# A change to a kernel

A Trainium2 kernel in raw Bass. Each change is traced through the code before it is run; then its result is given, and at the end why.

## The inputs

The reference program's inputs, by name, type and shape:

~~~text
x: float32 [64, 64, 256]
ctx_2048: float32 [64, 64, 256]
L0_xattn_ln_w: float32 [256]
L0_xattn_ln_b: float32 [256]
L0_xattn_wq: float32 [2048, 256]
L0_xattn_wq_scale: float32 []
L0_xattn_q_in_scale: float32 [256]
L0_xattn_wqx: float32 [2048, 256]
L0_xattn_wqx_scale: float32 []
L0_xattn_qx_in_scale: float32 [256]
L0_xattn_wk: float32 [1024, 256]
L0_xattn_wk_scale: float32 []
L0_xattn_k_in_scale: float32 [256]
L0_xattn_wv: float32 [1024, 256]
L0_xattn_wv_scale: float32 []
L0_xattn_v_in_scale: float32 [256]
L0_xattn_w_kv_x: float32 [2048, 256]
L0_xattn_qln_w: float32 [128]
L0_xattn_qln_b: float32 [128]
L0_xattn_kln_w: float32 [128]
L0_xattn_kln_b: float32 [128]
L0_xattn_qxln_w: float32 [128]
L0_xattn_qxln_b: float32 [128]
L0_xattn_kxln_w: float32 [128]
L0_xattn_kxln_b: float32 [128]
L0_xattn_wproj: float32 [256, 4096]
L0_xattn_proj_w_scale: float32 []
L0_xattn_proj_in_scale: float32 []
L0_xattn_proj_smooth: float32 [4096]
L0_ffn_gate_w: float32 [8, 256]
L0_ffn_w1: float32 [8, 256, 176]
L0_ffn_w3: float32 [8, 256, 176]
L0_ffn_w2: float32 [8, 176, 256]
L0_ffn_sw1: float32 [256, 352]
L0_ffn_sw3: float32 [256, 352]
L0_ffn_sw2: float32 [352, 256]
~~~

## The kernel

This version passes the check below. Parts that the changes do not touch are left out, as marked.

~~~python
from contextlib import ExitStack
import concourse.bass as bass
from concourse import mybir
F32 = mybir.dt.float32
F16 = mybir.dt.float16
BF16 = mybir.dt.bfloat16
U16 = mybir.dt.uint16
ALU = mybir.AluOpType
ACT = mybir.ActivationFunctionType
AX = mybir.AxisListType
RMAX = bass.bass_isa.ReduceOp.max
P = 128
# ... lines 13 to 15 left out
E, I, SI = 8, 176, 352
NE = E + SI // I
FI = NE * I
NU = -(-FI // 256)
NB = -(-FI // 512)
BLK = 512
# ... lines 22 to 31 left out
V_SMOOTH, V_WS, V_PW, V_PI = 20, 52, 56, 57
# ... lines 33 to 37 left out
UNITS = {(0, "late"): 0, (1, "early"): 1, (1, "mid"): 2, (1, "late"): 3, (2, "early"): 4, (2, "mid"): 5, (3, "early"): 6}
def back(t, j, d):
    return t + (j - d) // 4, (j - d) % 4
def bass_xattn_moe(nc, x, cond, wqT, wkT, wvT, wqxT, wkvT, wprojT, w1T, w3T, w2, gateT, vecs, out):
    es = ExitStack()
    with es:
        def sb(name, shape, dt=F32):
            return es.enter_context(nc.sbuf_tensor(name, shape, dt))
        def sem(name):
            return es.enter_context(nc.semaphore(name))
# ... lines 48 to 52 left out
        w_gate = sb("w_gate", [P, KC, E])
        vec = sb("vec", [P, NV])
        ident = sb("ident", [P, P])
        ident16 = sb("ident16", [P, P], BF16)
        expert_rows = sb("expert_rows", [P, 2 * NU * P], BF16)
        tri = sb("tri", [P, E, E])
# ... lines 59 to 64 left out
        absmax = sb("absmax", [P, NA + 2 * NB, KC])
        rowmax = sb("rowmax", [P, NA + 2 * NB])
        peak = sb("peak", [P, NA + 2 * NB])
        factor = sb("factor", [P, NA + 2 * NB, KC])
# ... lines 69 to 72 left out
        half_up = sb("half_up", [P, NB])
        both_up = sb("both_up", [P, NB])
# ... lines 75 to 112 left out
        g_col = sb("g_col", [P, 8])
        g_sh = sb("g_sh", [P, E])
        g_ex = sb("g_ex", [P, E])
        g_sc = sb("g_sc", [P, E])
        g_gt = sb("g_gt", [P, E, E])
        g_eq = sb("g_eq", [P, E, E])
        g_rank = sb("g_rank", [P, E])
        g_sel = sb("g_sel", [P, E])
        comb = sb("comb", [P, E])
        rest = sb("rest", [P, E])
        comb3 = sb("comb3", [P, 4, 32], BF16)
        combT = sb("combT", [P, P], BF16)
# ... lines 125 to 129 left out
        bank = [es.enter_context(nc.psum_tensor(f"bank{i}", [P, 512], F32)) for i in range(8)]
        P_BANK, T_BANK, S_BANK, V_BANK, H_BANK, Y_BANK = (0, 1), (2, 3), 4, 5, 6, 7
# ... lines 132 to 150 left out
        xn_transposed, gate_done, comb_transposed = sem("xn_transposed"), sem("gate_done"), sem("comb_transposed")
        spread_done, up_done, down_done = sem("spread_done"), sem("up_done"), sem("down_done")
        zT_ready, condT_ready, raw_ready, v_ready = sem("zT_ready"), sem("condT_ready"), sem("raw_ready"), sem("v_ready")
        qkT_ready, exp_done, pT_ready, cat_scaled = sem("qkT_ready"), sem("exp_done"), sem("pT_ready"), sem("cat_scaled")
        xnT_ready, gexp_done, combT_ready = sem("xnT_ready"), sem("gate_exp_done"), sem("combT_ready")
        combs_ready, tanh_done = sem("combs_ready"), sem("tanh_done")
        ln1_step, xqkv_step, xx_step = sem("ln1_step"), sem("xqkv_step"), sem("xx_step")
        stats_done, xhat_ready, soft_step, quant_step = sem("stats_done"), sem("xhat_ready"), sem("soft_step"), sem("quant_step")
        o_added, ln2_step, parts_step, gate_step = sem("o_added"), sem("ln2_step"), sem("parts_step"), sem("gate_step")
        gated, out_ready, comb3_ready = sem("gated"), sem("out_ready"), sem("comb3_ready")
        ln1_pow, ln2_pow, rstd_step, p_ready = sem("ln1_pow"), sem("ln2_pow"), sem("rstd_step"), sem("p_ready")
        x1_kept, act_ready = sem("x1_kept"), sem("act_ready")
        def after(eng, s, per, t, k):
            if not isinstance(t, int):
                eng.wait_ge(s, per * t + k)
            elif per * t + k > 0:
                eng.wait_ge(s, min(per * t + k, per * TILES))
# ... lines 168 to 170 left out
        def has(t, j=0):
            return not isinstance(t, int) or 0 <= 4 * t + j < QUADS
        def ffn(t):
            return not isinstance(t, int) or 0 <= t < TILES
# ... lines 175 to 190 left out
        for w, src in enumerate((w1T, w3T)):
            for b in range(NB):
# ... lines 193 to 196 left out
            _, n, _, ty, d = items[k]
            if ty is not None:
                return [(w_attn[:, d, part, c, :], 0, BLK)]
            w, b = d
            return [(w_up[:, 2 * b + u, part, w, c, 0:min(256, n - 256 * u)], 256 * u, min(256, n - 256 * u))
                    for u in range(2) if n > 256 * u]
# ... lines 203 to 208 stand in the diff
            sp.dma_start(vec[:, :], vecs).then_inc(s_vec, 16)
            for k in range(NI):
                if k >= 3:
                    sp.wait_ge(low_done, k - 2)
                sp.dma_start(staged(k), items[k][0].rearrange("(c p) n -> p c n", p=P)).then_inc(s_stage[k % 3], 16)
                if k == 2:
# ... lines 215 to 254 left out
        def _(pool):
# ... lines 256 to 261 left out
            for m in (ident, ident16):
# ... lines 263 to 265 left out
            made(pool.memset(tri[:, :, :], 1.0))
            made(pool.affine_select(out=tri[:, :, :], in_=tri[:, :, :], compare_op=ALU.is_ge, fill=0.0, base=-1,
                                    pattern=[[1, E], [-1, E]], channel_multiplier=0))
            made(pool.memset(comb3[:, :, :], 0.0))
            made(pool.memset(comb3[:, 0, E:NE], 0.5))
# ... lines 271 to 282 left out
            def power(s, dst, src, per, t, k):
                pool.tensor_scalar(dst, src, 1.0, EPS, ALU.mult, ALU.add).then_inc(s, 1)
                after(pool, s, per, t, k + 1)
                pool.tensor_tensor(dst, dst, minus_half[:, 0:1], ALU.pow).then_inc(s, 1)
            def step(t, j):
                def weigh(place):
                    u, f = UNITS.get((j, place)), t - 2
                    if u is None or not ffn(f):
                        return
                    after(pool, gated, 14, f, 2 * u + 2)
                    after(pool, combs_ready, NB, f, u // 2 + 1)
# ... lines 294 to 297 left out
                    pool.tensor_tensor(act_ff[:, u % 2, :, :], gu[:, :, :], combs[:, 2 * u:2 * u + 2, :],
                                       ALU.mult).then_inc(act_ready, 1)
                if ffn(t - 1) and j == 3:
# ... lines 301 to 303 left out
                if has(t, j):
# ... lines 305 to 307 left out
                    t2, j2 = back(t, j, 2)
                    after(pool, xhat_ready, 12, t2, 3 * j2 + 3)
                    k = 7 * j
                    pool.tensor_tensor(st_a[:, :], stats[:, b, :, 2], stats[:, b, :, 5], ALU.add).then_inc(rstd_step, 1)
                    pool.tensor_tensor(st_b[:, :], me, mo, ALU.subtract).then_inc(rstd_step, 1)
                    after(pool, rstd_step, 28, t, k + 1)
                    pool.tensor_tensor(st_a[:, :], st_a[:, :], eps_head[:, j, :], ALU.add).then_inc(rstd_step, 1)
                    after(pool, rstd_step, 28, t, k + 2)
                    pool.tensor_tensor(st_b[:, :], st_b[:, :], st_b[:, :], ALU.mult).then_inc(rstd_step, 1)
                    after_apart(pool, rstd_step, 28, t, k + 4)
                    pool.tensor_scalar(st_b[:, :], st_b[:, :], P / 4.0, 0.0, ALU.mult, ALU.add).then_inc(rstd_step, 1)
                    after(pool, rstd_step, 28, t, k + 5)
                    pool.tensor_tensor(st_a[:, :], st_a[:, :], st_b[:, :], ALU.add).then_inc(rstd_step, 1)
                    after(pool, rstd_step, 28, t, k + 6)
                    pool.tensor_tensor(rstd[:, b, :], st_a[:, :], minus_half[:, :], ALU.pow).then_inc(rstd_step, 1)
                t1, j1 = back(t, j, 1)
                if has(t1, j1):
                    after(pool, exp_done, 4, t1, j1 + 1)
                    after(pool, soft_step, 16, t1, 4 * j1 + 4)
                    t2, j2 = back(t, j, 2)
                    after(pool, p_transposed, 4, t2, j2 + 1)
                    pool.tensor_tensor(probs[:, :, :].rearrange("p g (b t) -> p (g b) t", b=2), ex[:, :, :],
                                       rinv[:, :].unsqueeze(2).broadcast_to([P, 8, 64]), ALU.mult).then_inc(p_ready, 1)
                weigh("mid")
                weigh("late")
# ... lines 333 to 338 left out
                if ffn(t - 1) and j == 3:
# ... lines 340 to 344 left out
        def _(act):
            act.wait_ge(pad_zeroed, 2)
            for k in range(NI):
                act.wait_ge(fac_step, 3 * k + 3)
                for c in range(KC):
                    for dst, c0, n in parts(k, 0, c):
                        last = act.activation(dst, staged(k)[:, c, c0:c0 + n], ACT.Copy, scale=factor[:, k, c:c + 1])
                last.then_inc(high_done, 1)
            for q in range(8):
                act.wait_ge(s_wp[q % 2], 16 * (q // 2 + 1))
                act.activation(w_proj[:, 4 * q:4 * q + 4, :].rearrange("p c n -> p (c n)"), stage[q % 2],
                               ACT.Copy).then_inc(wproj_cast, 1)
# ... lines 357 to 359 left out
            def step(t, j):
                b = j % 2
                t1, j1 = back(t, j, 1)
                t2, j2 = back(t, j, 2)
                cross1 = j1 >= 2
                def evac_T(blk):
                    ln = (V_KXLN if cross1 else V_KLN) if blk == 0 else (V_QXLN if cross1 else V_QLN)
                    after(act, qk_transposed, 12, t1, 3 * j1 + blk + 1)
                    if blk == 0:
                        after(act, scores_done, 4, t2, j2 + 1)
                    tb = T_BANK[blk % 2]
                    act.activation(qkT[:, 4 * blk:4 * blk + 4, :].rearrange("p a b -> p (a b)"), bank[tb][:, :],
                                   ACT.Identity, scale=ln_scale[:, (ln - V_QLN) // 2:(ln - V_QLN) // 2 + 1],
                                   bias=vec[:, ln + 1:ln + 2]).then_inc(qkT_ready, 1)
                def evac_raw(blk):
                    after(act, proj_done, 16, t, 4 * j + blk + 1)
                    after(act, qk_transposed, 12, t2, 3 * j2 + blk + 1)
                    act.activation(raw[:, b, 4 * blk:4 * blk + 4, :].rearrange("p a b -> p (a b)"),
                                   bank[P_BANK[blk % 2]][:, :], ACT.Copy).then_inc(raw_ready, 1)
                def scale_cat(half):
                    if not has(t2, j2):
                        return
                    after(act, pv_done, 8, t2, 2 * j2 + half + 1)
                    t3, j3 = back(t, j, 3)
                    after(act, quant_step, 20, t3, 5 * j3 + 5)
                    for i in range(4):
                        lc = 4 * half + i
                        last = act.activation(cat[:, lc, :], bank[V_BANK][:, i * P:i * P + P], ACT.Copy,
                                              scale=inv_smooth[:, 8 * j2 + lc:8 * j2 + lc + 1])
                    last.then_inc(cat_scaled, 1)
                def tanh(place):
                    u, f = UNITS.get((j, place)), t - 2
                    if u is None or not ffn(f):
                        return
                    after(act, up_done, NU, f, u + 1)
                    after(act, gated, 14, f, 2 * u)
                    act.activation(th[:, :, :].rearrange("p c n -> p (c n)"), bank[H_BANK][:, 0:256], ACT.Tanh,
                                   scale=half_up[:, u // 2:u // 2 + 1]).then_inc(tanh_done, 1)
                if has(t1, j1):
# ... lines 399 to 402 left out
                if has(t1, j1):
                    evac_T(2)
                if has(t, j):
                    evac_raw(1)
                tanh("early")
                if ffn(t - 1) and j == 3:
                    after(act, xn_transposed, 1, t - 1, 1)
                    after(act, gate_done, 1, t - 2, 1)
# ... lines 411 to 420 stand in the diff
                    after(act, xqkv_step, 6, t, 1)
                    for c in range(KC):
                        last = act.activation(zT[:, c, :], bank[T_BANK[0]][:, c * P:c * P + P], ACT.Identity,
                                              scale=vec[:, V_LNW + c:V_LNW + c + 1], bias=vec[:, V_LNB + c:V_LNB + c + 1])
                    last.then_inc(zT_ready, 1)
                if has(t, j):
                    evac_raw(2)
                if has(t2, j2):
                    after(act, p_transposed, 4, t2, j2 + 1)
                    t3, j3 = back(t, j, 3)
                    after(act, pv_done, 8, t3, 2 * j3 + 2)
                    tb = bank[T_BANK[1]][:, :].rearrange("p (g n) -> p g n", g=4)
                    act.activation(pT[0:64, :, 0, :], tb[0:64], ACT.Copy)
                    act.activation(pT[64:128, :, 1, :], tb[64:128], ACT.Copy).then_inc(pT_ready, 1)
                if has(t1, j1):
                    after(act, soft_step, 16, t1, 4 * j1 + 2)
                    after(act, p_ready, 4, t2, j2 + 1)
                    act.activation(ex[:, :, :], shifted[:, :, :], ACT.Exp, scale=SCALE).then_inc(exp_done, 1)
                if has(t, j):
# ... lines 440 to 442 left out
                    act.activation(vals[:, j, :], bank[P_BANK[1]][:, :], ACT.Copy, scale=sc).then_inc(v_ready, 1)
                if has(t) and j == 0:
                    after(act, c_transposed, 1, t, 1)
                    after(act, proj_done, 16, t - 1, 16)
                    act.activation(condT[:, :, :].rearrange("p c n -> p (c n)"), bank[T_BANK[0]][:, 0:H],
                                   ACT.Copy).then_inc(condT_ready, 1)
                def spread_out(q):
                    if q == 0:
                        after(act, act_ready, NU, t - 3, NU)
# ... lines 452 to 472 stand in the diff
            dve.memset(w_up[:, NU - 1, :, :, :, :], 0.0).then_inc(pad_zeroed, 1)
            dve.memset(w_down[96:128, 2 * NU - 1, :], 0.0).then_inc(pad_zeroed, 1)
            dve.wait_ge(s_vec, 16)
            dve.wait_ge(pad_zeroed, 2)
            def measure(k):
# ... lines 478 to 481 left out
                if centred:
                    w8 = w.rearrange("p c (h d) -> p (c h) d", d=P)
                    n = 3 * sum(items[i][2] for i in range(k))
                    dve.tensor_reduce(hs, w8, AX.X, ALU.add).then_inc(prep_centred, 1)
                    dve.wait_ge(prep_centred, n + 1)
                    dve.tensor_scalar(hs, hs, -1.0 / P, None, ALU.mult).then_inc(prep_centred, 1)
                    dve.wait_ge(prep_centred, n + 2)
                    dve.tensor_tensor(w8, w8, hs.unsqueeze(2).broadcast_to([P, 8, P]), ALU.add).then_inc(prep_centred, 1)
                    dve.wait_ge(prep_centred, n + 3)
                dve.tensor_reduce(absmax[:, k, :], w, AX.X, ALU.max, apply_absolute_value=True).then_inc(prep_max, 1)
                dve.wait_ge(prep_max, k + 1)
                if ty is not None:
                    dve.tensor_tensor(absmax[:, k, :], absmax[:, k, :], vec[:, V_IN + 2 * ty:V_IN + 2 * ty + 2],
                                      ALU.mult).then_inc(prep_scaled, 1)
                    dve.wait_ge(prep_scaled, k + 1)
                dve.tensor_reduce(rowmax[:, k:k + 1], absmax[:, k, :], AX.X, ALU.max,
                                  apply_absolute_value=True).then_inc(peak_step, 1)
            def split(k):
                _, n, centred, ty, _ = items[k]
                dve.wait_ge(factor_ready, k + 1)
                dve.tensor_scalar(peak[:, k:k + 1], peak[:, k:k + 1], 1e-30, 1.0 / TOP, ALU.max, ALU.mult).then_inc(fac_step, 1)
                dve.wait_ge(fac_step, 3 * k + 1)
                dve.reciprocal(rowmax[:, k:k + 1], peak[:, k:k + 1]).then_inc(fac_step, 1)
# ... lines 505 to 507 left out
                else:
                    dve.tensor_scalar(factor[:, k, :], vec[:, V_IN + 2 * ty:V_IN + 2 * ty + 2], rowmax[:, k:k + 1],
                                      None, ALU.mult).then_inc(fac_step, 1)
                dve.wait_ge(fac_step, 3 * k + 3)
            def low(k):
                dve.wait_ge(high_done, k + 1)
                for c in range(KC):
                    his = parts(k, 0, c)
                    for (dst, c0, n), (hi, _, _) in zip(parts(k, 1, c), his):
                        last = dve.scalar_tensor_tensor(dst, staged(k)[:, c, c0:c0 + n], factor[:, k, c:c + 1], hi,
                                                        ALU.mult, ALU.subtract)
                last.then_inc(low_done, 1)
# ... lines 520 to 526 left out
            for c in range(KC):
                w8 = w_kv[:, c, 0:1024].rearrange("p (h d) -> p h d", d=P)
                dve.tensor_reduce(headsum[:, c, :], w8, AX.X, ALU.add).then_inc(tab_step, 1)
            dve.wait_ge(tab_step, 2)
            dve.tensor_scalar(headsum[:, :, :], headsum[:, :, :], -1.0 / P, None, ALU.mult).then_inc(tab_step, 1)
            dve.wait_ge(tab_step, 3)
            for c in range(KC):
                w8 = w_kv[:, c, 0:1024].rearrange("p (h d) -> p h d", d=P)
                dve.tensor_tensor(w8, w8, headsum[:, c, :].unsqueeze(2).broadcast_to([P, 8, P]), ALU.add)\
                   .then_inc(tab_step, 1)
            for ty, (a, n) in enumerate(((0, 4), (4, 2), (6, 2), (8, 4))):
                last = dve.tensor_scalar(sigma[:, a:a + n], peak[:, a:a + n], vec[:, V_WS + ty:V_WS + ty + 1], None, ALU.mult)
            last.then_inc(tab_step, 1)
            dve.wait_ge(tab_step, 6)
            dve.reciprocal(isig[:, :], sigma[:, :]).then_inc(tab_step, 1)
            dve.wait_ge(tab_step, 7)
            dve.scalar_tensor_tensor(eps_blk[:, :], isig[:, :], P * EPS, isig[:, :], ALU.mult, ALU.mult).then_inc(tab_step, 1)
            dve.wait_ge(tab_step, 8)
            dve.wait_ge(const_step, 18)
            for j in range(4):
                if j < 2:
                    dve.tensor_copy(eps_head[:, j, 0:4], eps_blk[:, 4 + j:5 + j].broadcast_to([P, 4]))
                for h in range(2):
                    k = 2 * (j % 2) + h + (8 if j >= 2 else 0)
                    last = dve.tensor_copy(eps_head[:, j, 4 + 4 * h:8 + 4 * h], eps_blk[:, k:k + 1].broadcast_to([P, 4]))
            last.then_inc(tab_step, 1)
            dve.reciprocal(inv_in[:, :], vec[:, V_IN:V_IN + 8])
            dve.reciprocal(inv_smooth[:, :], vec[:, V_SMOOTH:V_SMOOTH + 32])
            dve.tensor_scalar(ln_scale[:, :], vec[:, V_QLN:V_QLN + 8:2], float(P) ** 0.5, None, ALU.mult).then_inc(tab_step, 1)
            dve.tensor_tensor(out_scale[:, :], vec[:, V_PW:V_PW + 1], vec[:, V_PI:V_PI + 1], ALU.mult).then_inc(tab_step, 1)
            dve.tensor_scalar(half_up[:, :], peak[:, NA:NA + NB], 0.5, None, ALU.mult).then_inc(tab_step, 1)
            dve.tensor_tensor(both_up[:, :], peak[:, NA:NA + NB], peak[:, NA + NB:NA + 2 * NB], ALU.mult).then_inc(tab_step, 1)
# ... lines 559 to 563 left out
            def quantise(s, t, src, mask, dst, per, k, wait_dst):
# ... lines 565 to 569 left out
                def magic():
                    after(dve, s, per, t, k + 2)
                    dve.tensor_scalar(mask, mask, FP8_MIN_NORMAL, ROUND3, ALU.max, ALU.mult).then_inc(s, 1)
                def push():
                    after(dve, s, per, t, k + 3)
                    dve.tensor_tensor(src, src, mask, ALU.add).then_inc(s, 1)
                def pull():
                    after(dve, s, per, t, k + 4)
                    wait_dst()
                    dve.tensor_tensor(dst, src, mask, ALU.subtract).then_inc(s, 1)
                return clip, binade, magic, push, pull
            def step(t, j):
                b = j % 2
                t1, j1 = back(t, j, 1)
                t2, j2 = back(t, j, 2)
# ... lines 585 to 595 left out
                def head_stats(blk):
# ... lines 597 to 599 left out
                    if blk == 0:
                        after(dve, rstd_step, 28, t2, 7 * j2 + 7)
                    for h in range(4 * blk, 4 * blk + 4):
                        last = dve.bn_stats(stats[:, b, h, :], raw[:, b, h, :])
                    if blk == 2:
                        last.then_inc(stats_done, 1)
                def normalise(blk):
# ... lines 607 to 611 left out
                    dve.tensor_tensor(r, r, rstd[:, b, 4 * blk:4 * blk + 4].unsqueeze(2).broadcast_to([P, 4, P]),
                                      ALU.mult).then_inc(xhat_ready, 1)
                f = t - 1
                routing = ffn(f) and j == 3
                lg = bank[H_BANK][:, 256:256 + E]
                sc_f = g_sc[:, :].unsqueeze(1).broadcast_to([P, E, E])
                sc_e = g_sc[:, :].unsqueeze(2).broadcast_to([P, E, E])
                sc = bank[S_BANK][:, :].rearrange("p (g t) -> p g t", t=64)
                def gate_unit(place):
                    u, fu = UNITS.get((j, place)), t - 2
                    if u is None or not ffn(fu):
                        return
                    after(dve, tanh_done, NU, fu, u + 1)
                    if u == 0:
                        after(dve, act_ready, NU, fu - 1, NU)
                    else:
                        after(dve, act_ready, NU, fu, u)
                    dve.scalar_tensor_tensor(gu[:, :, :].rearrange(flat), th[:, :, :].rearrange(flat), 1.0,
                                             bank[H_BANK][:, 0:256], ALU.add, ALU.mult).then_inc(gated, 1)
                    after(dve, gated, 14, fu, 2 * u + 1)
                    dve.tensor_tensor(gu[:, :, :].rearrange(flat), gu[:, :, :].rearrange(flat),
                                      bank[H_BANK][:, 256:512], ALU.mult).then_inc(gated, 1)
                def scaled_input(ty):
                    for c in range(KC):
                        last = dve.tensor_scalar(xs[:, ty, c, :], zT[:, c, :], inv_in[:, 2 * ty + c:2 * ty + c + 1], None, ALU.mult)
                    return last
                xclip = xbinade = xmagic = xpush = xpull = nothing
                if has(t + 1) and j == 2:
                    whole = "p a b c -> p (a b c)"
                    xclip, xbinade, xmagic, xpush, xpull = quantise(
                        xqkv_step, t + 1, xs[:, 0:3].rearrange(whole), xm[:, 0:3].rearrange(whole),
                        xq[:, 0:3].rearrange(whole), 6, 1, lambda: after(dve, proj_done, 16, t, 8))
                if has(t) and j == 0:
# ... lines 645 to 653 stand in the diff
                if has(t + 1) and j == 2:
                    after(dve, ln1_pow, 4, t + 1, 4)
                    after(dve, z_transposed, 1, t, 1)
                    dve.tensor_scalar(zln[:, :], yln[:, :], ln_mv[:, 0:1], ln_r[:, :], ALU.subtract, ALU.mult).then_inc(ln1_step, 1)
                binade()
                if routing:
# ... lines 660 to 666 stand in the diff
                push()
# ... lines 668 to 678 stand in the diff
                    dve.tensor_copy(xnp[:, 0, :, :], xnT[:, :, :]).then_inc(parts_step, 1)
# ... lines 680 to 685 stand in the diff
                if has(t1, j1):
                    after(dve, soft_step, 16, t1, 4 * j1 + 1)
                    after(dve, exp_done, 4, t2, j2 + 1)
                    dve.tensor_tensor(shifted[:, :, :], sc, smax[:, :].unsqueeze(2).broadcast_to([P, 8, 64]),
                                      ALU.subtract).then_inc(soft_step, 1)
                if has(t + 1) and j == 0:
# ... lines 692 to 695 left out
                if has(t) and j == 0:
                    after(dve, zT_ready, 1, t, 1)
                    scaled_input(TX).then_inc(xx_step, 1)
                if has(t + 1) and j == 2:
                    after(dve, zT_ready, 1, t + 1, 1)
                    for ty in (TQ, TK, TV):
                        last = scaled_input(ty)
                    last.then_inc(xqkv_step, 1)
                if routing:
                    after(dve, gate_done, 1, f, 1)
                    dve.tensor_reduce(g_col[:, 0:1], lg, AX.X, ALU.max).then_inc(gate_step, 1)
                if has(t1, j1):
                    after(dve, exp_done, 4, t1, j1 + 1)
                    after(dve, p_ready, 4, t2, j2 + 1)
                    dve.tensor_reduce(rsum[:, :], ex[:, :, :], AX.X, ALU.add).then_inc(soft_step, 1)
                if routing:
                    after(dve, gate_step, 17, f, 1)
                    dve.tensor_scalar(g_sh[:, :], lg, g_col[:, 0:1], None, ALU.subtract).then_inc(gate_step, 1)
# ... lines 714 to 718 left out
                if has(t1, j1):
                    after(dve, soft_step, 16, t1, 4 * j1 + 3)
                    dve.reciprocal(rinv[:, :], rsum[:, :]).then_inc(soft_step, 1)
                xbinade()
                gate_unit("mid")
# ... lines 724 to 728 left out
                if routing:
                    after(dve, gexp_done, 1, f, 1)
                    dve.tensor_reduce(g_col[:, 1:2], g_ex[:, :], AX.X, ALU.add).then_inc(gate_step, 1)
                if ffn(t - 2) and j == 3:
# ... lines 733 to 735 left out
                    dve.tensor_tensor(yout[:, :], bank[Y_BANK][:, 0:H], x1keep[:, :], ALU.add).then_inc(out_ready, 1)
                if routing:
                    after(dve, gate_step, 17, f, 3)
                    dve.reciprocal(g_col[:, 2:3], g_col[:, 1:2]).then_inc(gate_step, 1)
                    after(dve, gate_step, 17, f, 4)
                    dve.tensor_scalar(g_sc[:, :], g_ex[:, :], g_col[:, 2:3], None, ALU.mult).then_inc(gate_step, 1)
                xpull()
                if has(t3, j3):
# ... lines 744 to 749 left out
                        after(dve, x1_kept, 1, t3 - 1, 1)
                    dst = x1 if j3 == 3 else xres
                    dve.scalar_tensor_tensor(dst[:, :], bank[S_BANK][:, 0:H], out_scale[:, :], xres[:, :],
                                             ALU.mult, ALU.add).then_inc(o_added, 1)
                gate_unit("late")
                if ffn(f) and j == 2:
# ... lines 756 to 788 stand in the diff
            pe.wait_ge(const_step, 18)
            pe.wait_ge(tab_step, 13)
            pe.wait_ge(low_done, NI)
            pe.wait_ge(high_done, NI)
            pe.wait_ge(wproj_cast, 8)
            pe.wait_ge(s_wd, 32)
            pe.wait_ge(s_wg, 16)
            def transposes(dst, src, n):
                for i in range(n):
                    last = nc.tensor.transpose(bank[dst][:, i * P:i * P + P], src(i), ident[:, :])
                return last
            def step(t, j):
                b = j % 2
                t1, j1 = back(t, j, 1)
                t2, j2 = back(t, j, 2)
                t3, j3 = back(t, j, 3)
                cross = j >= 2
                def transpose_qk(blk):
                    after(pe, xhat_ready, 12, t1, 3 * j1 + blk + 1)
                    if blk == 0:
                        after(pe, qkT_ready, 12, t2, 3 * j2 + 3)
                        if has(t + 1) and j == 3:
# ... lines 811 to 816 stand in the diff
                        after(pe, pT_ready, 4, t3, j3 + 1)
                    else:
                        after(pe, qkT_ready, 12, t1, 3 * j1 + 1)
                    tb = bank[T_BANK[blk % 2]]
                    by_head = tb[:, :].rearrange("p (g b h s) -> p g h b s", g=2, b=2, h=2)
                    for i in range(4):
                        dst = tb[:, i * P:i * P + P] if blk == 0 else by_head[:, i // 2, i % 2]
                        last = nc.tensor.transpose(dst, raw[:, 1 - b, 4 * blk + i, :], ident[:, :])
                    last.then_inc(qk_transposed, 1)
                def project(blk):
                    if blk == 0:
                        after(pe, raw_ready, 12, t1, 3 * j1 + 3)
                        if j == 0:
                            after(pe, xqkv_step, 6, t, 6)
                        if j == 2:
                            after(pe, condT_ready, 1, t, 1)
                            after(pe, xx_step, 6, t, 6)
                    elif blk == 1:
                        after(pe, v_ready, 4, t1, j1 + 1)
                    else:
                        after(pe, raw_ready, 12, t, 3 * j + blk - 1)
                    dst = bank[P_BANK[blk % 2]][:, :]
                    if cross and blk in (0, 3):
                        c0 = (1024 if blk == 3 else 0) + 512 * (j % 2)
                        for c in range(KC):
                            last = nc.tensor.matmul(dst, condT[:, c, :], w_kv[:, c, c0:c0 + BLK],
                                                    start=(c == 0), stop=(c == KC - 1))
                    else:
# ... lines 845 to 848 left out
                        for c in range(KC):
                            for part in range(2):
                                last = nc.tensor.matmul(dst, xq[:, ty, c, :], w_attn[:, w, part, c, :],
                                                        start=(c == 0 and part == 0), stop=(c == KC - 1 and part == 1))
                    last.then_inc(proj_done, 1)
                def values(half):
                    if half == 0:
                        after(pe, pT_ready, 4, t2, j2 + 1)
                        after(pe, v_ready, 4, t2, j2 + 1)
                        after(pe, cat_scaled, 8, t3, 2 * j3 + 2)
                    else:
                        after(pe, cat_scaled, 8, t2, 2 * j2 + 1)
                    for i in range(2):
                        g = 2 * half + i
                        last = nc.tensor.matmul(bank[V_BANK][:, 256 * i:256 * i + 256], vals[:, j2, g * P:g * P + P],
                                                pT[:, g, :, :].rearrange("p b (h s) -> p h b s", h=2),
                                                start=True, stop=True)
                    last.then_inc(pv_done, 1)
# ... lines 867 to 873 stand in the diff
                    for w in range(2):
                        for ch in range(2):
                            dst = bank[H_BANK][:, 256 * w + P * ch:256 * w + P * ch + P]
                            n = 0
                            for c in range(KC):
                                for wp, xp in ((0, 0), (0, 1), (1, 0)):
                                    last = nc.tensor.matmul(dst, w_up[:, u, wp, w, c, P * ch:P * ch + P], xnp[:, xp, c, :],
                                                            start=(n == 0), stop=(n == 5))
                                    n += 1
                    last.then_inc(up_done, 1)
                def down(u):
# ... lines 885 to 904 stand in the diff
                    u = UNITS.get((j, place))
                    if ffn(t - 2) and u is not None:
                        up(u)
                        if u > 0:
                            down(u - 1)
                if has(t1, j1):
# ... lines 911 to 913 left out
                    project(0)
                if has(t1, j1):
                    transpose_qk(2)
                if has(t, j):
                    project(1)
                feed("early")
                if ffn(t - 1) and j == 3:
# ... lines 921 to 930 stand in the diff
                    transposes(T_BANK[0], lambda i: zln[:, i * P:i * P + P], 2).then_inc(z_transposed, 1)
                if has(t, j):
                    project(2)
                if has(t1, j1):
                    after(pe, qkT_ready, 12, t1, 3 * j1 + 3)
                    t4, j4 = back(t, j, 4)
                    after(pe, o_added, 4, t4, j4 + 1)
                    for g in range(4):
                        for bt in range(2):
                            last = nc.tensor.matmul(bank[S_BANK][:, P * g + 64 * bt:P * g + 64 * bt + 64],
                                                    qkT[:, 4 + 2 * g + bt, :],
                                                    qkT[:, g, 64 * bt:64 * bt + 64], start=True, stop=True)
                    last.then_inc(scores_done, 1)
                if has(t2, j2):
                    after(pe, p_ready, 4, t2, j2 + 1)
                    after(pe, qkT_ready, 12, t1, 3 * j1 + 2)
                    transposes(T_BANK[1], lambda i: probs[:, i, :], 4).then_inc(p_transposed, 1)
                if has(t, j):
                    project(3)
                if has(t) and j == 0:
                    after(pe, c_in, 16, t, 16)
                    after(pe, qkT_ready, 12, t1, 3 * j1 + 3)
                    transposes(T_BANK[0], lambda i: cin[:, i * P:i * P + P], 2).then_inc(c_transposed, 1)
                if ffn(t - 1) and j == 3:
                    after(pe, xnT_ready, 1, t - 1, 1)
                    after(pe, gated, 14, t - 2, 14)
                    for c in range(KC):
# ... lines 958 to 969 stand in the diff
                    for i in range(8):
# ... lines 971 to 984 stand in the diff
    import concourse.bacc as bacc
    from concourse.bass_utils import run_bass_kernel_spmd
    pre = "L0_xattn_"
    ff = "L0_ffn_"
    a = {k: np.asarray(v) for k, v in a.items()}
    def turned(w):
        return np.ascontiguousarray(w.T)
    def inner(w, s):
        return np.ascontiguousarray(np.concatenate([np.transpose(w, (1, 0, 2)).reshape(H, E * I), s], axis=1))
    def column(v):
        return v.reshape(-1, P).T
    def spread(v):
        return np.broadcast_to(v.reshape(1, 1), (P, 1))
# ... lines 998 to 1000 left out
    vecs = np.ascontiguousarray(np.concatenate([column(a[pre + n]) for n in names] + [spread(a[pre + n]) for n in scalars],
                                               axis=1))
    arrays = {
# ... lines 1004 to 1007 left out
        "w2": np.ascontiguousarray(np.concatenate([a[ff + "w2"].reshape(E * I, H), a[ff + "sw2"]], axis=0)),
# ... lines 1009 to 1016 left out
~~~

## The check

Each version is built for the chip and then run in the instruction-level simulator with its race detector on. The run must end, and the outputs must be finite and agree with the reference within bounds. A version can fail by a data race, a semaphore race, a deadlock, NaN or inf, wrong values, a read of memory that it has not written, or a refusal by the build. The simulator fills memory that was never written with NaN and refuses most reads of bytes that still belong to an earlier tile. The race detector takes semaphore waits and drains, with what follows from them, as order. Queue order serves between TensorE's matmuls and transposes, except in the row-tile case below; on another engine it does not order a compute instruction's write after an earlier compute instruction's read, whatever the distance. It also counts as data races, when nothing orders them, two engines on one PSUM bank and 32-partition quadrant, reads included; two matmuls from different row tiles of one tiling mode into one bank and quadrant; and two Pool instructions in which different Q7 cores both read or both write the same 16 partitions, the cores being counted from each operand's start partition. A wait on an engine's compute instruction covers its earlier compute instructions. Most reads of SBUF or PSUM bytes last written under another tensor's name are refused, padding included.

## Change 1, to the kernel above

~~~diff
--- before.py
+++ after.py
@@ -203,6 +203,8 @@
         def staged(k):
             n = items[k][1]
             return stage[k % 3][:, 0:KC * n].rearrange("p (c n) -> p c n", c=KC)
+        def spread_to(q, a, b):
+            return bank[Y_BANK if q == 0 else T_BANK[0]][:, P * a:P * b]
         block = es.enter_context(nc.Block())
         @block.sync
         def _(sp):
@@ -411,10 +413,6 @@
                     after(act, parts_step, 2, t - 2, 2)
                     act.activation(xnT[:, :, :].rearrange("p c n -> p (c n)"), bank[T_BANK[0]][:, 0:H],
                                    ACT.Copy).then_inc(xnT_ready, 1)
-                if ffn(t - 2) and j == 0:
-                    after(act, comb_transposed, 1, t - 2, 1)
-                    after(act, spread_done, NB, t - 3, NB)
-                    act.activation(combT[:, :], bank[H_BANK][:, 384:448].bitcast(BF16), ACT.Copy).then_inc(combT_ready, 1)
                 if has(t + 1) and j == 2:
                     after(act, z_transposed, 1, t + 1, 1)
                     after(act, xx_step, 6, t, 1)
@@ -452,21 +450,26 @@
                     n = min(4, 2 * NU - 4 * q)
                     after(act, spread_done, NB, t - 2, q + 1)
                     act.activation(combs[:, 4 * q:4 * q + n, :].rearrange("p c n -> p (c n)"),
-                                   bank[(H_BANK, Y_BANK)[q % 2]][:, 0:n * P], ACT.Copy,
+                                   spread_to(q, 0, n), ACT.Copy,
                                    scale=both_up[:, q:q + 1]).then_inc(combs_ready, 1)
+                if ffn(t - 2) and j == 0:
+                    after(act, comb_transposed, 1, t - 2, 1)
+                    after(act, spread_done, NB, t - 3, NB)
+                    act.activation(combT[:, :], bank[H_BANK][:, 384:448].bitcast(BF16), ACT.Copy).then_inc(combT_ready, 1)
+                scale_cat(0)
+                tanh("mid")
                 if ffn(t - 2) and j == 0:
                     spread_out(0)
                     spread_out(1)
-                tanh("mid")
-                scale_cat(0)
-                if ffn(t - 2) and j == 0:
-                    spread_out(2)
-                    spread_out(3)
                 if ffn(t - 1) and j == 3:
                     after(act, gate_step, 17, t - 1, 2)
                     act.activation(g_ex[:, :], g_sh[:, :], ACT.Exp).then_inc(gexp_done, 1)
+                if ffn(t - 2) and j == 1:
+                    spread_out(2)
+                if ffn(t - 2) and j == 2:
+                    spread_out(3)
+                scale_cat(1)
                 tanh("late")
-                scale_cat(1)
             run(act, step)
         @block.vector
         def _(dve):
@@ -645,9 +648,66 @@
                     xclip, xbinade, xmagic, xpush, xpull = quantise(
                         xx_step, t, xs[:, 3].rearrange(flat), xm[:, 3].rearrange(flat),
                         xq[:, 3].rearrange(flat), 6, 1, lambda: after(dve, proj_done, 16, t - 1, 16))
+                due = ffn(t - 2) and j == 0
+                def rank_greater():
+                    if due:
+                        after(dve, gate_step, 17, t - 2, 5)
+                        dve.tensor_tensor(g_gt[:, :, :], sc_f, sc_e, ALU.is_gt).then_inc(gate_step, 1)
+                def rank_equal():
+                    if due:
+                        dve.tensor_tensor(g_eq[:, :, :], sc_f, sc_e, ALU.is_equal).then_inc(gate_step, 1)
+                def rank_before():
+                    if due:
+                        after(dve, gate_step, 17, t - 2, 7)
+                        dve.tensor_tensor(g_eq[:, :, :], g_eq[:, :, :], tri[:, :, :], ALU.mult).then_inc(gate_step, 1)
+                def rank_ahead():
+                    if due:
+                        after(dve, gate_step, 17, t - 2, 8)
+                        dve.tensor_tensor(g_gt[:, :, :], g_gt[:, :, :], g_eq[:, :, :], ALU.add).then_inc(gate_step, 1)
+                def rank_sum():
+                    if due:
+                        after(dve, gate_step, 17, t - 2, 9)
+                        dve.tensor_reduce(g_rank[:, :], g_gt[:, :, :], AX.X, ALU.add).then_inc(gate_step, 1)
+                def select():
+                    if due:
+                        after(dve, gate_step, 17, t - 2, 10)
+                        dve.scalar_tensor_tensor(g_sel[:, :], g_rank[:, :], 1.5, g_sc[:, :], ALU.is_lt,
+                                                 ALU.mult).then_inc(gate_step, 1)
+                def select_sum():
+                    if due:
+                        after(dve, gate_step, 17, t - 2, 11)
+                        dve.tensor_reduce(g_col[:, 3:4], g_sel[:, :], AX.X, ALU.add).then_inc(gate_step, 1)
+                def select_inverse():
+                    if due:
+                        after(dve, gate_step, 17, t - 2, 12)
+                        dve.reciprocal(g_col[:, 4:5], g_col[:, 3:4]).then_inc(gate_step, 1)
+                def weights():
+                    if due:
+                        after(dve, gate_step, 17, t - 2, 13)
+                        dve.tensor_scalar(comb[:, :], g_sel[:, :], g_col[:, 4:5], 0.5, ALU.mult, ALU.mult).then_inc(gate_step, 1)
+                def weights_high():
+                    if due:
+                        after(dve, gate_step, 17, t - 2, 14)
+                        after(dve, comb_transposed, 1, t - 3, 1)
+                        dve.tensor_copy(comb3[:, 0, 0:E], comb[:, :]).then_inc(gate_step, 1)
+                def weights_rest():
+                    if due:
+                        after(dve, gate_step, 17, t - 2, 15)
+                        dve.tensor_tensor(rest[:, :], comb[:, :], comb3[:, 0, 0:E], ALU.subtract).then_inc(gate_step, 1)
+                def weights_middle():
+                    if due:
+                        after(dve, gate_step, 17, t - 2, 16)
+                        dve.tensor_copy(comb3[:, 1, 0:E], rest[:, :]).then_inc(gate_step, 1)
+                def weights_low():
+                    if due:
+                        after(dve, gate_step, 17, t - 2, 17)
+                        dve.tensor_tensor(comb3[:, 2, 0:E], rest[:, :], comb3[:, 1, 0:E], ALU.subtract).then_inc(comb3_ready, 1)
+                rank_greater()
+                rank_equal()
                 if has(t3, j3):
                     after(dve, cat_scaled, 8, t3, 2 * j3 + 2)
                 clip()
+                rank_before()
                 if has(t + 1) and j == 1:
                     after(dve, ln1_pow, 4, t + 1, 2)
                     dve.tensor_scalar(yln[:, :], xin[:, :], ln_mv[:, 0:1], ln_r[:, :], ALU.subtract, ALU.mult).then_inc(ln1_step, 1)
@@ -660,7 +720,9 @@
                     after(dve, ln2_pow, 2, f, 2)
                     after(dve, xn_transposed, 1, f - 1, 1)
                     dve.tensor_scalar(xn[:, :], x1[:, :], f_mv[:, 0:1], f_r[:, :], ALU.subtract, ALU.mult).then_inc(ln2_step, 1)
+                rank_ahead()
                 magic()
+                rank_sum()
                 if has(t + 1) and j == 1:
                     after(dve, ln1_step, 6, t + 1, 3)
                     dve.bn_stats(ln_stat[:, :], yln[:, :]).then_inc(ln1_step, 1)
@@ -668,11 +730,18 @@
                 if has(t + 1) and j == 1:
                     after_apart(dve, ln1_step, 6, t + 1, 4)
                     dve.bn_aggr(ln_mv[:, :], ln_stat[:, :]).then_inc(ln1_step, 1)
+                select()
                 pull()
+                select_sum()
                 head_stats(0)
+                select_inverse()
+                weights()
                 head_stats(1)
+                weights_high()
                 gate_unit("early")
+                weights_rest()
                 head_stats(2)
+                weights_middle()
                 if routing:
                     after(dve, xnT_ready, 1, f, 1)
                     after(dve, up_done, NU, f - 1, NU)
@@ -680,6 +749,7 @@
                 if has(t1, j1):
                     after(dve, scores_done, 4, t1, j1 + 1)
                     dve.tensor_reduce(smax[:, :], sc, AX.X, ALU.max).then_inc(soft_step, 1)
+                weights_low()
                 if routing:
                     after(dve, parts_step, 2, f, 1)
                     dve.tensor_tensor(xnp[:, 1, :, :], xnT[:, :, :], xnp[:, 0, :, :], ALU.subtract).then_inc(parts_step, 1)
@@ -756,33 +826,6 @@
                     after(dve, o_added, 4, f, 4)
                     after(dve, ln2_pow, 2, f - 1, 1)
                     norm_stats(ln2_step, 3, f, 0, x1, f_stat, f_mv)
-                if routing:
-                    after(dve, gate_step, 17, f, 5)
-                    dve.tensor_tensor(g_gt[:, :, :], sc_f, sc_e, ALU.is_gt).then_inc(gate_step, 1)
-                    dve.tensor_tensor(g_eq[:, :, :], sc_f, sc_e, ALU.is_equal).then_inc(gate_step, 1)
-                    after(dve, gate_step, 17, f, 7)
-                    dve.tensor_tensor(g_eq[:, :, :], g_eq[:, :, :], tri[:, :, :], ALU.mult).then_inc(gate_step, 1)
-                    after(dve, gate_step, 17, f, 8)
-                    dve.tensor_tensor(g_gt[:, :, :], g_gt[:, :, :], g_eq[:, :, :], ALU.add).then_inc(gate_step, 1)
-                    after(dve, gate_step, 17, f, 9)
-                    dve.tensor_reduce(g_rank[:, :], g_gt[:, :, :], AX.X, ALU.add).then_inc(gate_step, 1)
-                    after(dve, gate_step, 17, f, 10)
-                    dve.scalar_tensor_tensor(g_sel[:, :], g_rank[:, :], 1.5, g_sc[:, :], ALU.is_lt, ALU.mult).then_inc(gate_step, 1)
-                    after(dve, gate_step, 17, f, 11)
-                    dve.tensor_reduce(g_col[:, 3:4], g_sel[:, :], AX.X, ALU.add).then_inc(gate_step, 1)
-                    after(dve, gate_step, 17, f, 12)
-                    dve.reciprocal(g_col[:, 4:5], g_col[:, 3:4]).then_inc(gate_step, 1)
-                    after(dve, gate_step, 17, f, 13)
-                    dve.tensor_scalar(comb[:, :], g_sel[:, :], g_col[:, 4:5], 0.5, ALU.mult, ALU.mult).then_inc(gate_step, 1)
-                    after(dve, gate_step, 17, f, 14)
-                    after(dve, comb_transposed, 1, f - 1, 1)
-                    dve.tensor_copy(comb3[:, 0, 0:E], comb[:, :]).then_inc(gate_step, 1)
-                    after(dve, gate_step, 17, f, 15)
-                    dve.tensor_tensor(rest[:, :], comb[:, :], comb3[:, 0, 0:E], ALU.subtract).then_inc(gate_step, 1)
-                    after(dve, gate_step, 17, f, 16)
-                    dve.tensor_copy(comb3[:, 1, 0:E], rest[:, :]).then_inc(gate_step, 1)
-                    after(dve, gate_step, 17, f, 17)
-                    dve.tensor_tensor(comb3[:, 2, 0:E], rest[:, :], comb3[:, 1, 0:E], ALU.subtract).then_inc(comb3_ready, 1)
             run(dve, step)
         @block.tensor
         def _(pe):
@@ -811,6 +854,12 @@
                             after(pe, zT_ready, 1, t + 1, 1)
                         if ffn(t - 2) and j == 0:
                             after(pe, xnT_ready, 1, t - 2, 1)
+                        if ffn(t - 2) and j == 1:
+                            after(pe, combs_ready, NB, t - 2, 2)
+                        if ffn(t - 2) and j == 2:
+                            after(pe, combs_ready, NB, t - 2, 3)
+                        if ffn(t - 2) and j == 3:
+                            after(pe, combs_ready, NB, t - 2, 4)
                         if has(t) and j == 1:
                             after(pe, condT_ready, 1, t, 1)
                     elif blk == 1:
@@ -867,7 +916,7 @@
                 def up(u):
                     fu = t - 2
                     if u == 0:
-                        after(pe, combs_ready, NB, fu, 3)
+                        after(pe, combT_ready, 1, fu, 1)
                         after(pe, parts_step, 2, fu, 2)
                     else:
                         after(pe, gated, 14, fu, 2 * u)
@@ -885,20 +934,25 @@
                     fu = t - 2
                     after(pe, act_ready, NU, fu, u + 1)
                     if u == 0:
-                        after(pe, combs_ready, NB, fu, NB)
+                        after(pe, combs_ready, NB, fu, 1)
                     for ch in range(2):
                         last = nc.tensor.matmul(bank[Y_BANK][:, 0:H], act_ff[:, u % 2, ch, :], w_down[:, 2 * u + ch, :],
                                                 start=(u == 0 and ch == 0), stop=(u == NU - 1 and ch == 1))
                     last.then_inc(down_done, 1)
                 def spread(q):
-                    if q >= 2:
-                        after(pe, combs_ready, NB, t - 2, q - 1)
-                    elif q == 0:
+                    if q == 0:
                         after(pe, combT_ready, 1, t - 2, 1)
-                    else:
                         after(pe, out_ready, 1, t - 3, 1)
+                    elif q == 1 and has(t):
+                        after(pe, condT_ready, 1, t, 1)
+                    elif q == 2:
+                        after(pe, qkT_ready, 12, t1, 3 * j1 + 3)
+                    elif q == 3:
+                        after(pe, qkT_ready, 12, t1, 3 * j1 + 3)
+                        if has(t + 1):
+                            after(pe, zT_ready, 1, t + 1, 1)
                     for i in range(4 * q, min(4 * q + 4, 2 * NU)):
-                        last = nc.tensor.matmul(bank[(H_BANK, Y_BANK)[q % 2]][:, P * (i % 4):P * (i % 4) + P],
+                        last = nc.tensor.matmul(spread_to(q, i % 4, i % 4 + 1),
                                                 expert_rows[:, P * i:P * i + P], combT[:, :], start=True, stop=True)
                     last.then_inc(spread_done, 1)
                 def feed(place):
@@ -921,10 +975,6 @@
                     after(pe, ln2_step, 3, t - 1, 3)
                     after(pe, qkT_ready, 12, t1, 3 * j1 + 3)
                     transposes(T_BANK[0], lambda i: xn[:, i * P:i * P + P], 2).then_inc(xn_transposed, 1)
-                if ffn(t - 2) and j == 0:
-                    after(pe, comb3_ready, 1, t - 2, 1)
-                    nc.tensor.transpose(bank[H_BANK][:, 384:448].bitcast(BF16), comb3[:, :, :].rearrange("p a b -> p (a b)"),
-                                        ident16[:, :]).then_inc(comb_transposed, 1)
                 if has(t + 1) and j == 2:
                     after(pe, ln1_step, 6, t + 1, 6)
                     after(pe, qkT_ready, 12, t1, 3 * j1 + 3)
@@ -958,12 +1008,17 @@
                         last = nc.tensor.matmul(bank[H_BANK][:, 256:256 + E], xnT[:, c, :], w_gate[:, c, :],
                                                 start=(c == 0), stop=(c == KC - 1))
                     last.then_inc(gate_done, 1)
+                if has(t2, j2):
+                    values(0)
                 if ffn(t - 2) and j == 3:
                     down(NU - 1)
                 if ffn(t - 2) and j == 0:
-                    spread(0)
-                    spread(1)
+                    after(pe, comb3_ready, 1, t - 2, 1)
+                    nc.tensor.transpose(bank[H_BANK][:, 384:448].bitcast(BF16), comb3[:, :, :].rearrange("p a b -> p (a b)"),
+                                        ident16[:, :]).then_inc(comb_transposed, 1)
                 feed("mid")
+                if ffn(t - 2) and j == 1:
+                    spread(2)
                 if has(t3, j3):
                     after(pe, quant_step, 20, t3, 5 * j3 + 5)
                     after(pe, soft_step, 16, t1, 4 * j1 + 2)
@@ -971,14 +1026,14 @@
                         last = nc.tensor.matmul(bank[S_BANK][:, 0:H], catq[:, i, :], w_proj[:, 8 * j3 + i, :],
                                                 start=(i == 0), stop=(i == 7))
                     last.then_inc(o_done, 1)
-                if has(t2, j2):
-                    values(0)
                 if ffn(t - 2) and j == 0:
-                    spread(2)
+                    spread(0)
+                    spread(1)
+                if ffn(t - 2) and j == 2:
                     spread(3)
-                feed("late")
                 if has(t2, j2):
                     values(1)
+                feed("late")
             run(pe, step)
 def kernel(**a):
     import numpy as np
~~~

### Trace

1. The diff, hunk by hunk:
   - `spread_to` puts q=0 in `Y_BANK` (bank 7) and q=1..3 in `T_BANK[0]` (bank 2).
   - ACT: the `combT` evacuation moves later. `spread_out(0)`/`(1)` stay at j=0, while `(2)` goes to j=1 and `(3)` to j=2. `scale_cat` and `tanh` are reordered.
   - DVE: the ranking chain moves from step f+1, j=3 to step f+2, j=0, in pieces (`gate_step`, `comb3_ready`).
   - PE `transpose_qk(0)` gains `combs_ready` waits 2, 3 and 4 at j=1, 2 and 3.
   - `up(0)` waits `combT_ready`. `down(0)` waits `combs_ready` 1.
   - `spread` has new waits.
   - The comb transpose, `values(0)`, the spreads and `feed("late")` move.

2. Constants. NE = 8 + 2 = 10, FI = 1760, NU = 7, NB = 4. `spread(3)` covers i = 12, 13, and `spread_out(3)` has n = 2, so the widths agree.

3. Does the ranking chain keep its `gate_step` counts? In routing, the max, shift, sum, reciprocal and scale make 1 to 5. After them gt 6, eq 7, tri 8, add 9, rank 10, select 11, sum 12, inverse 13, weights 14, high 15, rest 16, middle 17, and then `comb3_ready`. Each wait names the preceding count, for tile t-2. The next routing block comes at j=3, after `weights_low` in queue order; its first writes to the shared buffers follow waits such as `after(dve, gate_step, 17, f, 1)`. The counts close.

4. Is the H bank safe? The comb transpose writes columns 384:448 after `comb3_ready`, which lies behind the DVE reads of the logits. Earlier, the gate matmul waited `gated` 14 of the previous tile. `up(0)` overwrites the bank only after `combT_ready`, which follows the ACT read. This closes, bank sharing included.

5. Is the Y bank safe? `spread(0)` waits `out_ready` of t-3, so yout's read has finished. `down(0)` waits `combs_ready` 1, the ACT read of that bank. Closed.

6. Do the new orders deadlock at j=0? PE runs `values(0)`, comb transpose, o matmul, `spread(0)`, `spread(1)`, `values(1)`, `up(0)`. ACT runs `combT`, `scale_cat(0)`, the two spread-outs, `scale_cat(1)`, tanh late. `values(1)` needs `scale_cat(0)`, whose input `values(0)` is already issued. `comb3_ready` comes from DVE after smax, which needs only the earlier scores. At j=1 `spread(2)` follows `feed("mid")` and precedes `values(1)`, while ACT puts `spread_out(2)` before `scale_cat(1)`. At j=2 the pattern is the same with q=3. No cycle among the printed lines.

7. Bank 2 in a middle trip, t between 2 and TILES-1. At j=0 `spread(1)` waits `condT_ready`, the last ACT read there. At j=1 `transpose_qk(0)` waits `combs_ready` 2, then `spread(2)` waits `qkT_ready` 3*j1+3. At j=2 the wait is 3, and `spread(3)` also waits `zT_ready` of t+1 if `has(t + 1)`. At j=3 the wait is 4, before `transpose_qk(0)`, and so also before the later xn transposes on the same in-order queue. The middle trips close.

8. The drain trips: these waits sit inside `transpose_qk`, called under `if has(t1, j1)`. What covers bank 2 when t = TILES?
   - At j=0, (t1, j1) = (TILES-1, 3) still exists, and scores waits `qkT_ready` before `spread(1)`. Good.
   - At j=1, (t1, j1) = (TILES, 0) does not exist. `spread(2)` overwrites what `spread_out(1)` reads. `up(1)` waits `gated` 2, which waits `tanh_done` 1. That tanh (0, "late") stands after `spread_out(1)` on ACT's strict FIFO, and a wait covers earlier instructions. Covered.
   - At j=2, `up(4)` waits `gated` 8, hence tanh 3 (1, "late"), after `spread_out(2)`. `spread(3)` is covered.

9. At t = TILES, j=3, `ffn(t - 1)` is true for tile TILES-1, so PE runs `transposes(T_BANK[0], lambda i: xn[...], 2)` into bank 2. `spread(3)` for tile TILES-2 filled bank 2 at j=2, and ACT's `spread_out(3)` reads columns 0:256 of it, the same 256 columns. What orders the transposes after that read?
   - `transpose_qk(0)` is skipped, because (t1, j1) = (TILES, 2), so `combs_ready` 4 is not awaited there.
   - `feed("early")`: `up(6)` waits `gated` 12, hence `tanh_done` 6, which is u=5 at (2, "mid"). On ACT, `tanh("mid")` precedes `spread_out(3)` in the same step, and UNITS has no (2, "late"). Not covering.
   - `down(5)` waits `act_ready` 6. `weigh` for u=5 waits `combs_ready` 5//2+1 = 3. Not covering. Only u=6 asks for 4, and `down(6)` follows the xn transposes.
   - `after(pe, qkT_ready, 12, t1, 3 * j1 + 3)` is clamped to 12*TILES, reached by `evac_T(2)` at t = TILES, j=0. Too early.

10. Can `ln2_step` 3 cover it indirectly? The xn write on DVE waits `ln2_pow` and `xn_transposed` of f-1. Its x1 input comes from o_added of (TILES-1, 3), whose o matmul stands before `spread(3)` on PE. Earlier DVE waits on ACT reach tanh 6, before `spread_out(3)`. `gate_unit("early")` for u=6 comes after xn in the DVE queue. On Pool, the lines holding the ln2 power are left out. If `weigh` of u=6 preceded that power, it would wait `gated` 14, which DVE issues after xn, which itself waits the power; that would be a cycle. So the power does not lie behind that `combs_ready` 4 wait. No printed chain reaches the ACT read.

11. The old code had no such exposure, since its spreads used the H and Y banks, never bank 2. The Trainium skill's PSUM page says TensorE writing and ScalarE reading one bank and quadrant at once is a collision. Here the bytes coincide too.

12. Weighing. Counts, the H and Y banks, middle trips and queue order all close. One access stays open: in the drain step t = TILES, j=3, PE's xn transposes write bank 2 with no wait that follows ACT's `spread_out(3)`. It needs no unusual schedule to be reported, since the detector judges by waits. The forecast is a data race on bank 2.

Verdict before the run: it fails with a data race (chance of passing: 10 in 100).

### Result

The version failed with a data race.

~~~text
PsumBankConflict: PSUM bank conflict (core 0): PE WRITE(bank2) and the earlier Activation READ(bank2) both use PSUM bank 2, partitions 0-31, and nothing orders them: the earlier instruction is Activation instruction #2893 and engine PE is only synchronized with Activation instructions through #2892.
Prior Instruction I-2251 : ACT Activation wait:S[spread_done]>=124 out=[dt.float32@combs_set+1536:[[1792, 128], [1, 256]]] in=[dt.float32@bank2_set:[[512, 128], [1, 256]], 0, dt.float32@both_up_set+3:[[4, 128], [1, 1]], 0] func=ActivationFunctionType.Copy  update:S[combs_ready]++1
Current Instruction I-7096 :  PE Matmult wait:S[qkT_ready]>=384 out=[dt.float32@bank2_set:[[512, 128], [1, 128]]] in=[dt.float32@ident_set:[[128, 128], [1, 128]], dt.float32@xn_set:[[256, 128], [1, 128]]] start_tensor_calc=True stop_tensor_calc=True is_transpose=True tile_size=(128, 128) tile_position=(0, 0) 
~~~

## Trying a fix

Step 9 found it: `spread_done` >= 124 is tile 30, `qkT_ready` >= 384 is 12*32, so PE's `xn` transpose at t = 32 follows Activation only through #2892, not read #2893. Waiting for all four `combs_ready` counts beside that transpose also serves where `transpose_qk` is skipped.

~~~diff
--- before.py
+++ after.py
@@ -975,4 +975,5 @@
                     after(pe, ln2_step, 3, t - 1, 3)
                     after(pe, qkT_ready, 12, t1, 3 * j1 + 3)
+                    after(pe, combs_ready, NB, t - 2, NB)
                     transposes(T_BANK[0], lambda i: xn[:, i * P:i * P + P], 2).then_inc(xn_transposed, 1)
                 if has(t + 1) and j == 2:
~~~

The wait reaches 4*30+4 = 124, the increment of `spread_out(3)`, before bank 2 is rewritten. At t = 1 the count is zero, and middle trips already wait for it. `spread_out(3)` belongs to j=2 and its spread is issued before, so no cycle appears. The other drain writes to bank 2 are covered by `gated` or `xnT_ready`. A fault in left-out lines or elsewhere in the moved chain remains the main risk. Chance of passing: 85 in 100.

The patched version passed the check.

The pass confirms that the patch cures the reported race and adds no deadlock in the simulator; the patched version was not run on a chip. Middle trips already made this wait, so it gives up only the unsafe overlap in the drain trip. The forecast's "covered by `gated` or `xnT_ready`" is false as a full list: at t = TILES, `spread(1)` is covered by `qkT_ready`. The printed lines show no second place to mend.

## Why change 1 failed

The deciding rule comes from the Trainium skill's PSUM page: TensorE writing and ScalarE reading one bank and quadrant together collide, and the hardware does not arbitrate. Before the change `(H_BANK, Y_BANK)[q % 2]` kept the spreads out of bank 2.

On a chip. A run whose timing lets them overlap would get the error or wrong data; the same columns could also be overwritten before the read.

The trace in hindsight. Step 9 decided it, naming the pair, the columns and the drain step. Step 11 holds as well. So does step 8: `up(1)` through `tanh_done` 1 covers `spread(2)`, and `up(4)` through `tanh_done` 4 covers `spread(3)`. The patched version passed with no wait added for either. Step 10 rested on left-out Pool lines for the ln2 power and argued around them by a cycle; the message settles that no ordering reached the read.

To carry over. When a change moves a PSUM result into a bank that another stage reuses, check that some wait that follows its reader still executes before the next write in the drain steps, where a guard such as `if has(t1, j1)` can drop the call holding it.
